# A change to a kernel

A Trainium2 kernel in Tile for eight cores. Each change is traced through the code before it is run; then its result is given, and at the end why.

## The inputs

From the reference program:

~~~python
kernel_name = 'mk_prb_d1_jaxref_r4_2ace6d'
_drawn_inputs = setup_float32
def setup_float32(seed: int=0):
    np.random.seed(seed)
    _w = jnp.asarray
    def _L0_attn_setup():
        import jax, jax.numpy as jnp
        import numpy as np
        HEADS = 16
        DIM_HEAD = 64
        SEG = 128
        P = 16
        def rmsnorm(x, g, eps=1e-06):
            var = jnp.mean(x * x, axis=-1, keepdims=True)
            return x * jax.lax.rsqrt(var + eps) * g
        key = jax.random.key(0)
        ks = jax.random.split(key, 6)
        B, S, D = (2, 1024, 256)
        inner = HEADS * DIM_HEAD
        return {'x': jax.random.normal(ks[0], (B, S, D), jnp.float32), 'gamma': jnp.ones((D,), jnp.float32), 'w_qkv': jax.random.normal(ks[1], (D, inner * 3), jnp.float32) * D ** (-0.5), 'w_out': jax.random.normal(ks[2], (inner, D), jnp.float32) * inner ** (-0.5), 'pm_k': jax.random.normal(ks[3], (HEADS, P, DIM_HEAD), jnp.float32) * 0.02, 'pm_v': jax.random.normal(ks[4], (HEADS, P, DIM_HEAD), jnp.float32) * 0.02}
    _L0_attn_in = _L0_attn_setup()
    def _L0_ffn_setup():
        import jax, jax.numpy as jnp
        import numpy as np
        B, T, D = (2, 256, 256)
        H, DK, K = (8, 128, 8)
        NKEYS = 64
        NEXP = NKEYS * NKEYS
        def _rmsnorm(x, w, eps=1e-06):
            inv = jax.lax.rsqrt(jnp.mean(x * x, axis=-1, keepdims=True) + eps)
            return x * inv * w
        key = jax.random.key(0)
        ks = jax.random.split(key, 5)
        return {'x': jax.random.normal(ks[0], (B, T, D), jnp.float32), 'w_q': jax.random.normal(ks[1], (H * 2 * DK, D), jnp.float32) * 0.02, 'keys': jax.random.normal(ks[2], (H, NKEYS, 2, DK), jnp.float32) * 0.02, 'expert_down': jax.random.normal(ks[3], (NEXP, D), jnp.float32) * 0.02, 'expert_up': jax.random.normal(ks[4], (NEXP, D), jnp.float32) * 0.02, 'norm_w': jnp.ones((D,), jnp.float32)}
    _L0_ffn_in = _L0_ffn_setup()
    _d = {'L0_attn_x': _L0_attn_in['x'], 'L0_attn_gamma': _L0_attn_in['gamma'], 'L0_attn_w_qkv': _L0_attn_in['w_qkv'], 'L0_attn_w_out': _L0_attn_in['w_out'], 'L0_attn_pm_k': _L0_attn_in['pm_k'], 'L0_attn_pm_v': _L0_attn_in['pm_v'], 'L0_ffn_w_q': _L0_ffn_in['w_q'], 'L0_ffn_keys': _L0_ffn_in['keys'], 'L0_ffn_expert_down': _L0_ffn_in['expert_down'], 'L0_ffn_expert_up': _L0_ffn_in['expert_up'], 'L0_ffn_norm_w': _L0_ffn_in['norm_w']}
    _x0 = _d['L0_attn_x']
    _d['L0_attn_x'] = jax.random.normal(jax.random.fold_in(jax.random.key(0), 1), (2, 2048, 256), dtype=_x0.dtype)
    del _x0
    return _d
def setup_float32(seed=0):
    import zlib
    import numpy as np
    out = dict(_drawn_inputs(seed))
    spreads = {'L0_attn_gamma': (1.0, 0.6), 'L0_ffn_norm_w': (1.0, 0.6)}
    factors = {'L0_attn_pm_k': 64.0,
     'L0_attn_pm_v': 200.0,
     'L0_ffn_w_q': 6.012,
     'L0_ffn_keys': 5.944,
     'L0_ffn_expert_down': 6.048,
     'L0_ffn_expert_up': 5.892,
     'L0_attn_w_qkv': 8.0,
     'L0_attn_w_out': 8.0}
    for name, (base, spread) in spreads.items():
        noise = np.random.default_rng([zlib.crc32(name.encode()), seed]).standard_normal(out[name].shape)
        drawn = base * np.exp(spread * noise) if base else spread * noise
        out[name] = jnp.asarray(drawn.astype(out[name].dtype))
    for name, factor in factors.items():
        out[name] = (out[name] * factor).astype(out[name].dtype)
    return out
def setup_inputs():
    return {k: jnp.asarray(v).astype(jnp.bfloat16) for k, v in setup_float32(0).items()}
~~~

## The kernel

This version passes the check below.

~~~python
import concourse.bass as bass
import concourse.tile as tile
from concourse import mybir
F32 = mybir.dt.float32
F16 = mybir.dt.float16
BF16 = mybir.dt.bfloat16
I32 = mybir.dt.int32
I16 = mybir.dt.int16
U16 = mybir.dt.uint16
ALU = mybir.AluOpType
ACT = mybir.ActivationFunctionType
AX = mybir.AxisListType
NEG = -1.0e30
TT = 4
def input_shard_spec():
    return {"L0_attn_x": ("core_a", ("core_b", "hbm"), None)}
def kernel(tc, ins, outs):
    nc = tc.nc
    x = ins["L0_attn_x"]
    out = outs[0]
    cp = tc.alloc_tile_pool(name="const", bufs=1)
    at = tc.alloc_tile_pool(name="at", bufs=1)
    dn = tc.alloc_tile_pool(name="dn", bufs=1, side="right")
    early = tc.alloc_tile_pool(name="early", bufs=1, side="right")
    ps = tc.alloc_tile_pool(name="ps", bufs=4, space=bass.MemoryType.PSUM)
    aux = tc.alloc_tile_pool(name="aux", bufs=2, space=bass.MemoryType.PSUM)
    def mm_bank():
        return ps.tile([128, 512], F32, tag="mm", name="mm", bufs=4)
    def tr_bank(shape, dt, name):
        return aux.tile(shape, dt, tag="tr", name=name, bufs=2)
    def o_bank(shape, name):
        return aux.tile(shape, F32, tag="o", name=name, bufs=2)
    x_sb = cp.tile([128, TT, 256], BF16, name="x_sb")
    nc.sync.dma_start(out=x_sb[:], in_=x[:, :, :].flatten_outer_dims().rearrange("(t p) d -> p t d", p=128))
    gam = cp.tile([128, 2], BF16, name="gam")
    nrm = cp.tile([128, 2], BF16, name="nrm")
    with nc.allow_non_contiguous_dma("tiny per-partition vectors"):
        nc.scalar.dma_start(out=gam[:], in_=ins["L0_attn_gamma"][:].rearrange("(c p) -> p c", p=128))
        nc.scalar.dma_start(out=nrm[:], in_=ins["L0_ffn_norm_w"][:].rearrange("(c p) -> p c", p=128))
    wqkv = at.tile([128, 2, 3072], BF16, name="wqkv")
    wsrc = ins["L0_attn_w_qkv"][:, :].rearrange("(c p) n -> p c n", p=128)
    def load_w(a, b):
        nc.sync.dma_start(out=wqkv[:, :, a:b], in_=wsrc[:, :, a:b])
    keysT = early.tile([128, 8, 64, 2], BF16, name="keysT")
    nc.sync.dma_start_transpose(out=keysT[:].rearrange("p h k s -> p (h k s)"), in_=ins["L0_ffn_keys"][:, :, :, :].rearrange("h k s d -> (h k s) d"))
    wq_sb = early.tile([128, 16, 256], BF16, name="wq_sb")
    for n in range(2):
        nc.sync.dma_start(out=wq_sb[:, 8 * n : 8 * n + 8, :], in_=ins["L0_ffn_w_q"][n * 1024 : (n + 1) * 1024, :].rearrange("(g p) d -> p g d", p=128))
    pmk_sb = cp.tile([128, 2, 2, 64], BF16, name="pmk_sb")
    pmv_sb = cp.tile([128, 2, 64], BF16, name="pmv_sb")
    pk = ins["L0_attn_pm_k"][:, :, :].rearrange("(g h) p d -> (h p) g d", g=2)
    pv = ins["L0_attn_pm_v"][:, :, :].rearrange("(g h) p d -> (h p) g d", g=2)
    for dup in range(2):
        nc.scalar.dma_start(out=pmk_sb[:, :, dup, :], in_=pk)
    nc.scalar.dma_start(out=pmv_sb[:], in_=pv)
    load_w(0, 512)
    load_w(1024, 1536)
    load_w(2048, 3072)
    load_w(512, 1024)
    load_w(1536, 2048)
    downT = dn.tile([128, 2, 4096], BF16, name="downT")
    for d in range(2):
        nc.sync.dma_start_transpose(out=downT[:, d, :], in_=ins["L0_ffn_expert_down"][:, d * 128 : (d + 1) * 128])
    wout = cp.tile([128, 8, 256], BF16, name="wout")
    nc.sync.dma_start(out=wout[:], in_=ins["L0_attn_w_out"][:, :].rearrange("(c p) d -> p c d", p=128))
    up_sb = cp.tile([128, 32, 256], BF16, name="up_sb")
    nc.sync.dma_start(out=up_sb[:], in_=ins["L0_ffn_expert_up"][:, :].rearrange("(r c) d -> r c d", c=32))
    def diag(dt, name):
        t = cp.tile([128, 128], dt, name=name)
        nc.gpsimd.memset(t[:], 0.0)
        nc.gpsimd.affine_select(out=t[:], in_=t[:], pattern=[[-1, 128]], compare_op=ALU.not_equal, fill=1.0, base=0, channel_multiplier=1)
        return t
    mhalf = cp.tile([128, TT], F32, name="mhalf")
    nc.gpsimd.memset(mhalf[:], -0.5)
    id32 = diag(F32, "id32")
    st = cp.tile([128, TT, 6], F32, name="st")
    mv = cp.tile([128, TT, 2], F32, name="mv")
    for t in range(TT):
        nc.vector.bn_stats(out=st[:, t, :], in_=x_sb[:, t, :])
        nc.vector.bn_aggr(out=mv[:, t, :], in_=st[:, t, :])
    ve = cp.tile([128, TT], F32, name="ve")
    dd = cp.tile([128, TT], F32, name="dd")
    rstd = cp.tile([128, TT], F32, name="rstd")
    nc.vector.tensor_scalar(out=ve[:], in0=mv[:, :, 1], scalar1=1e-5, scalar2=1e-6, op0=ALU.add, op1=ALU.mult)
    nc.vector.tensor_tensor(out=dd[:], in0=ve[:], in1=mv[:, :, 1], op=ALU.add)
    nc.gpsimd.tensor_tensor(out=rstd[:], in0=dd[:], in1=mhalf[:], op=ALU.pow)
    y = early.tile([128, TT, 256], F32, name="y")
    for t in range(TT):
        nc.vector.tensor_scalar(out=y[:, t, :], in0=x_sb[:, t, :], scalar1=mv[:, t, 0:1], scalar2=rstd[:, t : t + 1], op0=ALU.subtract, op1=ALU.mult)
    g32 = cp.tile([128, 2, 2], F32, name="g32")
    nc.vector.tensor_copy(out=g32[:, 0, :], in_=gam[:])
    nc.vector.tensor_copy(out=g32[:, 1, :], in_=nrm[:])
    hT = cp.tile([128, 2, 512], F16, name="hT")
    xT = cp.tile([128, 2, 512], F16, name="xT")
    for c in range(2):
        yp = mm_bank()
        for t in range(TT):
            nc.tensor.transpose(yp[:, t * 128 : (t + 1) * 128], y[:, t, c * 128 : (c + 1) * 128], id32[:])
        for g in range(2):
            nc.vector.tensor_scalar(out=xT[:, c, g * 256 : (g + 1) * 256].rearrange("p (h w q) -> p w h q", h=2, w=2), in0=yp[:, g * 256 : (g + 1) * 256].rearrange("p (w h q) -> p w h q", h=2, w=2),
                                    scalar1=g32[:, 1, c : c + 1], scalar2=None, op0=ALU.mult)
        nc.scalar.activation(out=hT[:, c, :], in_=yp[:], func=ACT.Copy, scale=g32[:, 0, c : c + 1])
    iota_k = early.tile([128, 8, 64], I32, name="iota_k")
    nc.gpsimd.iota(iota_k[:], pattern=[[0, 8], [1, 64]], base=0, channel_multiplier=0)
    idb = diag(BF16, "idb")
    pmkbd = cp.tile([128, 8, 2, 16], BF16, name="pmkbd")
    nc.gpsimd.memset(pmkbd[:], 0.0)
    maskr = cp.tile([128, 4, 128], BF16, name="maskr")
    nc.gpsimd.memset(maskr[:], 0.0)
    nc.gpsimd.affine_select(out=maskr[:], in_=maskr[:], pattern=[[0, 4], [-1, 128]], compare_op=ALU.is_ge, fill=NEG, base=0, channel_multiplier=1)
    V = at.tile([128, TT, 16, 65], BF16, name="V")
    nc.gpsimd.memset(V[:, :, :, 64:65], 1.0)
    blk = cp.tile([128, 8], F32, name="blk")
    pmvbd = cp.tile([128, 2, 8, 65], BF16, name="pmvbd")
    iota16 = cp.tile([128, 16, 128], I16, name="iota16")
    def late_constants():
        nc.gpsimd.memset(blk[:], 1.0)
        nc.gpsimd.affine_select(out=blk[:], in_=blk[:], pattern=[[-16, 8]], compare_op=ALU.is_ge, fill=0.0, base=0, channel_multiplier=1)
        nc.gpsimd.affine_select(out=blk[:], in_=blk[:], pattern=[[16, 8]], compare_op=ALU.is_ge, fill=0.0, base=15, channel_multiplier=-1)
        nc.gpsimd.tensor_copy(out=pmvbd[:, 0, :, 64], in_=blk[:])
        nc.gpsimd.tensor_copy(out=pmvbd[:, 1, :, 64], in_=blk[:])
        for h in range(8):
            nc.gpsimd.tensor_scalar(out=pmvbd[:, :, h, 0:64], in0=pmv_sb[:], scalar1=blk[:, h : h + 1], scalar2=None, op0=ALU.mult)
        nc.gpsimd.iota(iota16[:], pattern=[[1, 16], [0, 128]], base=0, channel_multiplier=0)
    M = early.tile([128, 2, 1024], F16, name="M")
    def key_matrix():
        for n in range(2):
            for c in range(2):
                mp = mm_bank()
                for g in range(8):
                    hs = n * 8 + g
                    nc.tensor.matmul(mp[:, g * 64 : (g + 1) * 64], lhsT=wq_sb[:, hs, c * 128 : (c + 1) * 128], rhs=keysT[:, hs // 2, :, hs % 2], start=True, stop=True)
                nc.scalar.copy(out=M[:, c, n * 512 : (n + 1) * 512], in_=mp[:])
    fin = cp.tile([128, TT, 64], F32, name="fin")
    xnat = xT[:].rearrange("p c (g h w q) -> p c g w h q", g=2, w=2, h=2)
    r16 = cp.tile([128, 256], I16, name="r16")
    r16x = cp.tile([128, 8, 256], I16, name="r16x")
    c16x = cp.tile([128, 2, 256], I16, name="c16x")
    fsb = cp.tile([128, 256], BF16, name="fsb")
    def topk(t):
        sk = early.tile([128, 16, 64], I32, name="sk", bufs=2)
        v = early.tile([128, 8, 2, 8], F32, name="v", bufs=2)
        for n in range(2):
            sp = mm_bank()
            for c in range(2):
                nc.tensor.matmul(sp[:], lhsT=xT[:, c, t * 128 : (t + 1) * 128], rhs=M[:, c, n * 512 : (n + 1) * 512], start=c == 0, stop=c == 1)
            nc.vector.scalar_tensor_tensor(
                out=sk[:, n * 8 : (n + 1) * 8, :].rearrange("p a b -> p (a b)"), in0=sp[:].bitcast(I32), scalar=-64,
                in1=iota_k[:].rearrange("p a b -> p (a b)"), op0=ALU.bitwise_and, op1=ALU.bitwise_or)
            for hs in range(n * 8, n * 8 + 8):
                nc.vector.max(out=v[:, hs // 2, hs % 2, :], in_=sk[:, hs, :].bitcast(F32))
            yield
        ii = early.tile([128, 8, 2, 8], I32, name="ii", bufs=2)
        nc.vector.tensor_single_scalar(out=ii[:].rearrange("p a b c -> p (a b c)"), in_=v[:].rearrange("p a b c -> p (a b c)").bitcast(I32), scalar=63, op=ALU.bitwise_and)
        i1 = early.tile([128, 8, 8], F32, name="i1", bufs=2)
        nc.gpsimd.tensor_scalar(out=i1[:], in0=ii[:, :, 0, :], scalar1=64.0, scalar2=8192.0, op0=ALU.mult, op1=ALU.add)
        i2 = early.tile([128, 8, 8], F32, name="i2", bufs=2)
        nc.gpsimd.tensor_copy(out=i2[:], in_=ii[:, :, 1, :])
        cand = early.tile([128, 8, 28], F32, name="cand", bufs=2)
        ee = early.tile([128, 8, 28], F32, name="ee", bufs=2)
        for (eng, o, a, b) in ((nc.gpsimd, cand, v[:, :, 0, :], v[:, :, 1, :]), (nc.gpsimd, ee, i1[:], i2[:])):
            eng.tensor_tensor(out=o[:, :, 0:16].rearrange("p h (a b) -> p h a b", a=2), in0=a[:, :, 0:2].unsqueeze(3).to_broadcast([128, 8, 2, 8]),
                              in1=b.unsqueeze(2).to_broadcast([128, 8, 2, 8]), op=ALU.add)
            eng.tensor_tensor(out=o[:, :, 16:28].rearrange("p h (a b) -> p h a b", a=6), in0=a[:, :, 2:8].unsqueeze(3).to_broadcast([128, 8, 6, 2]),
                              in1=b[:, :, 0:2].unsqueeze(2).to_broadcast([128, 8, 6, 2]), op=ALU.add)
        top = early.tile([128, 8, 8], F32, name="top", bufs=2)
        for h in range(8):
            nc.vector.max(out=top[:, h, :], in_=cand[:, h, :])
        yield
        key = early.tile([128, 8, 28, 2], U16, name="key", bufs=2)
        nc.gpsimd.tensor_scalar(out=key[:, :, :, 0].bitcast(BF16), in0=cand[:], scalar1=0.0, scalar2=None, op0=ALU.max)
        ge = early.tile([128, 8, 28], F32, name="ge", bufs=2)
        nc.vector.tensor_tensor(out=ge[:], in0=cand[:], in1=top[:, :, 7:8].to_broadcast([128, 8, 28]), op=ALU.is_ge)
        nc.gpsimd.tensor_tensor(out=key[:, :, :, 1], in0=ge[:], in1=ee[:], op=ALU.mult)
        yield
        for h in range(8):
            nc.vector.max(out=fin[:, t, h * 8 : (h + 1) * 8], in_=key[:, h, :, :].rearrange("p a b -> p (a b)").bitcast(F32))
        if t % 2 == 1:
            g = t // 2
            fp = tr_bank([128, 128], F32, "fp")
            nc.tensor.transpose(fp[:], fin[:, 2 * g : 2 * g + 2, :].rearrange("p t k -> p (t k)"), id32[:])
            pair = fp[:].bitcast(U16).rearrange("p (u two) -> p u two", two=2)
            sl = slice(g * 128, (g + 1) * 128)
            nc.vector.tensor_scalar(out=r16[:, sl].bitcast(U16), in0=pair[:, :, 1], scalar1=5, scalar2=127, op0=ALU.logical_shift_right, op1=ALU.bitwise_and)
            nc.vector.tensor_single_scalar(out=c16x[:, 0, sl].bitcast(U16), in_=pair[:, :, 1], scalar=31, op=ALU.bitwise_and)
            nc.vector.tensor_copy(out=fsb[:, sl], in_=pair[:, :, 0].bitcast(BF16))
            nc.gpsimd.tensor_single_scalar(out=c16x[:, 1, sl], in_=c16x[:, 0, sl], scalar=-16.0, op=ALU.add)
            for i in range(8):
                nc.gpsimd.tensor_single_scalar(out=r16x[:, i, sl], in_=r16[:, sl], scalar=-16.0 * i, op=ALU.add)
        yield
    G = cp.tile([128, 32, 512], BF16, name="G")
    B = [cp.tile([128, 32, 128], BF16, name=f"B{g}") for g in range(2)]
    y_sb = cp.tile([128, TT, 256], BF16, name="y_sb")
    A = [None, None]
    dview = downT[:].rearrange("p d (r c) -> p d c r", c=32)
    def activations(g):
        sl = slice(g * 256, (g + 1) * 256)
        for cp_ in range(16):
            dp = mm_bank()
            for c2 in range(2):
                for d in range(2):
                    nc.tensor.matmul(dp[:, c2 * 256 : (c2 + 1) * 256], lhsT=dview[:, d, 2 * cp_ + c2, :], rhs=xnat[:, d, g], start=d == 0, stop=d == 1)
            nc.scalar.activation(out=G[:, 2 * cp_ : 2 * cp_ + 2, sl], in_=dp[:].rearrange("p (c t) -> p c t", c=2), func=ACT.Gelu)
            yield
    def onehots_b(g):
        sl = slice(g * 128, (g + 1) * 128)
        for i in range(2):
            csl = slice(16 * i, 16 * i + 16)
            nc.vector.tensor_tensor(out=B[g][:, csl, :], in0=c16x[:, i : i + 1, sl].to_broadcast([128, 16, 128]), in1=iota16[:], op=ALU.is_equal)
            nc.vector.tensor_tensor(out=B[g][:, csl, :], in0=B[g][:, csl, :], in1=fsb[:, sl].unsqueeze(1).to_broadcast([128, 16, 128]), op=ALU.mult)
            yield
    def onehots_a(g):
        sl = slice(g * 128, (g + 1) * 128)
        for i in range(8):
            nc.vector.tensor_tensor(out=A[g][:, 16 * i : 16 * i + 16, :], in0=r16x[:, i : i + 1, sl].to_broadcast([128, 16, 128]), in1=iota16[:], op=ALU.is_equal)
            yield
    def select(g, pool, ubs):
        for ub in ubs:
            w16 = pool.tile([128, 2, 32, 16], BF16, name="w16", bufs=2)
            wb = [mm_bank(), mm_bank()]
            for u in range(16):
                for h in range(2):
                    psl = slice(h * 64, h * 64 + 64)
                    nc.tensor.matmul(wb[h][:, u * 32 : (u + 1) * 32], lhsT=A[g][psl, :, ub * 16 + u], rhs=B[g][psl, :, ub * 16 + u], start=True, stop=True)
            for h in range(2):
                nc.scalar.copy(out=w16[:, h].rearrange("p c u -> p u c"), in_=wb[h][:].rearrange("p (u c) -> p u c", u=16))
            gh = G[:].rearrange("p c (w h q) -> p w h c q", w=TT, h=2)[:, g * 2 + ub // 4, :, :, (ub % 4) * 16 : (ub % 4) * 16 + 16]
            nc.vector.tensor_tensor(out=gh, in0=w16[:], in1=gh, op=ALU.mult)
            yield
    def chain(*gens):
        for x_ in gens:
            yield from x_
    def drain(gen, n=1000):
        for _ in range(n):
            if next(gen, "end") == "end":
                return
    OT = cp.tile([128, 8, 512], BF16, name="OT")
    def values():
        for t in range(TT):
            for n in range(2):
                vp = mm_bank()
                for c in range(2):
                    nc.tensor.matmul(vp[:], lhsT=hT[:, c, t * 128 : (t + 1) * 128], rhs=wqkv[:, c, 2048 + n * 512 : 2048 + (n + 1) * 512], start=c == 0, stop=c == 1)
                nc.scalar.copy(out=V[:, t, n * 8 : (n + 1) * 8, 0:64], in_=vp[:].rearrange("p (h d) -> p h d", d=64))
    def attention(g, fill, n1, n2):
        pmS = at.tile([128, 4, 4, 2, 16], F32, name="pmS")
        mx = at.tile([128, 4, 4, 2], F32, name="mx", bufs=2)
        nm_ = at.tile([128, 4, 4, 2], F32, name="nm", bufs=2)
        PT = []
        for j in range(4):
            hp = g * 4 + j
            qp = mm_bank()
            for c in range(2):
                nc.tensor.matmul(qp[:], lhsT=wqkv[:, c, hp * 128 : (hp + 1) * 128], rhs=hT[:, c, :], start=c == 0, stop=c == 1)
            q = at.tile([128, 512], F16, name="q", bufs=2)
            nc.scalar.copy(out=q[:], in_=qp[:])
            kp = mm_bank()
            for c in range(2):
                nc.tensor.matmul(kp[:], lhsT=wqkv[:, c, 1024 + hp * 128 : 1024 + (hp + 1) * 128], rhs=hT[:, c, :], start=c == 0, stop=c == 1)
            k = at.tile([128, 512], F16, name="k", bufs=2)
            nc.scalar.copy(out=k[:], in_=kp[:])
            pmp = o_bank([128, 4, 2, 16], "pmp")
            for w in range(TT):
                nc.tensor.matmul(pmp[:, w].rearrange("p a b -> p (a b)"), lhsT=q[:, w * 128 : (w + 1) * 128], rhs=pmkbd[:, hp, :, :].rearrange("p a b -> p (a b)"), start=True, stop=True)
            nc.scalar.copy(out=pmS[:, j].rearrange("p a b c -> p (a b c)"), in_=pmp[:].rearrange("p a b c -> p (a b c)"))
            nc.vector.tensor_reduce(out=mx[:, j], in_=pmp[:], axis=AX.X, op=ALU.max)
            mm = at.tile([128, 4, 2], F32, name="mmx", bufs=2)
            sbs = [mm_bank(), mm_bank()]
            for h2 in range(2):
                nc.tensor.matmul(sbs[h2][:], lhsT=idb[:], rhs=maskr[:].rearrange("p a b -> p (a b)"), start=True, stop=False)
            for w in range(TT):
                wsl = slice(w * 128, (w + 1) * 128)
                for h2 in range(2):
                    psl = slice(h2 * 64, h2 * 64 + 64)
                    nc.tensor.matmul(sbs[h2][:, wsl], lhsT=q[psl, wsl], rhs=k[psl, wsl], start=False, stop=w == TT - 1)
            for h2 in range(2):
                nc.vector.tensor_reduce(out=mm[:, :, h2], in_=sbs[h2][:].rearrange("p (w k) -> p w k", w=4), axis=AX.X, op=ALU.max)
            nc.vector.tensor_tensor(out=mx[:, j], in0=mx[:, j], in1=mm[:], op=ALU.max)
            nc.vector.tensor_single_scalar(out=nm_[:, j], in_=mx[:, j], scalar=-0.125, op=ALU.mult)
            P = at.tile([128, 4, 2, 128], BF16, name="P", bufs=2)
            tp = tr_bank([128, 4, 2, 128], BF16, "tpp")
            for h2 in range(2):
                for w in range(TT):
                    nc.scalar.activation(out=P[:, w, h2, :], in_=sbs[h2][:, w * 128 : (w + 1) * 128], func=ACT.Exp, bias=nm_[:, j, w, h2 : h2 + 1], scale=0.125)
                    nc.tensor.transpose(tp[:, w, h2, :], P[:, w, h2, :], idb[:])
            pt_ = at.tile([128, 4, 2, 128], BF16, tag=f"PT{j}", name=f"PT{j}")
            nc.scalar.copy(out=pt_[:], in_=tp[:])
            PT.append(pt_)
            drain(fill, n1)
        if g == 0:
            values()
        nc.vector.tensor_tensor(out=pmS[:].rearrange("p a b c d -> p (a b c) d"), in0=pmS[:].rearrange("p a b c d -> p (a b c) d"),
                                in1=mx[:].rearrange("p a b c -> p (a b c)").unsqueeze(2).to_broadcast([128, 32, 16]), op=ALU.subtract)
        Pp = at.tile([128, 4, 4, 32], BF16, name="Pp")
        nc.scalar.activation(out=Pp[:].rearrange("p w j x -> p j w x"), in_=pmS[:].rearrange("p j w a b -> p j w (a b)"), func=ACT.Exp, scale=0.125)
        tp = tr_bank([128, 4, 128], BF16, "tpm")
        for w in range(TT):
            nc.tensor.transpose(tp[:, w, :], Pp[:, w, :, :].rearrange("p j x -> p (j x)"), idb[:])
        PpT = at.tile([128, 512], BF16, name="PpT", bufs=2)
        nc.scalar.copy(out=PpT[:], in_=tp[:].rearrange("p a b -> p (a b)"))
        for jj in range(2):
            O = at.tile([128, 4, 2, 128], BF16, name="O", bufs=1)
            for j2 in range(2):
                j = jj * 2 + j2
                hp = g * 4 + j
                for wh in range(2):
                    ob = o_bank([128, 2, 2, 65], "ob")
                    for w2 in range(2):
                        w = wh * 2 + w2
                        nc.tensor.matmul(ob[:, w2, :, :].rearrange("p h e -> p (h e)"), lhsT=PpT[:, w * 128 : (w + 1) * 128],
                                         rhs=pmvbd[:, g, 2 * j : 2 * j + 2, :].rearrange("p h e -> p (h e)"), start=w2 == 0, stop=False)
                    for w2 in range(2):
                        w = wh * 2 + w2
                        for h2 in range(2):
                            nc.tensor.matmul(ob[:, w2, h2, :], lhsT=PT[j][:, w, h2, :], rhs=V[:, w, hp * 2 + h2, :], start=False, stop=w2 == 1 and h2 == 1)
                    rz = at.tile([128, 2, 2], F32, name="rz", bufs=2)
                    nc.vector.reciprocal(out=rz[:], in_=ob[:, :, :, 64])
                    nc.vector.tensor_tensor(out=O[:, wh * 2 : wh * 2 + 2, j2, :].rearrange("p w (h d) -> p w h d", h=2), in0=ob[:, :, :, 0:64],
                                            in1=rz[:].unsqueeze(3).to_broadcast([128, 2, 2, 64]), op=ALU.mult)
                drain(fill, n2)
            tp = tr_bank([128, 2, 4, 128], BF16, "tpo")
            for j2 in range(2):
                for w in range(TT):
                    nc.tensor.transpose(tp[:, j2, w, :], O[:, w, j2, :], idb[:])
            nc.scalar.copy(out=OT[:, g * 4 + jj * 2 : g * 4 + jj * 2 + 2, :].rearrange("p j n -> p (j n)"), in_=tp[:].rearrange("p j w n -> p (j w n)"))
    key_matrix()
    for g in range(2):
        kp2 = tr_bank([128, 128], BF16, "kp2")
        nc.tensor.transpose(kp2[:], pmk_sb[:, g, :, :].rearrange("p a d -> p (a d)"), idb[:])
        kv = kp2[:].rearrange("p (j h q) -> p j h q", j=4, h=2)
        for h2 in range(2):
            psl = slice(h2 * 64, h2 * 64 + 64)
            nc.scalar.copy(out=pmkbd[psl, g * 4 : g * 4 + 4, h2, :], in_=kv[psl, :, h2, :])
    tk = chain(topk(0), topk(1), topk(2), topk(3))
    drain(tk, 2)
    late_constants()
    attention(0, tk, 3, 2)
    drain(tk)
    early.release()
    a0 = tc.alloc_tile_pool(name="a0", bufs=1, side="right", reuse_waits="tile")
    A[0] = a0.tile([128, 128, 128], BF16, name="A0")
    drain(activations(0))
    work = chain(onehots_b(0), onehots_a(0), select(0, a0, range(8)), onehots_b(1))
    drain(work, 4)
    attention(1, work, 3, 2)
    at.release()
    aux.release()
    a1 = tc.alloc_tile_pool(name="a1", bufs=1, reuse_waits="tile")
    pf = tc.alloc_tile_pool(name="pf", bufs=1, space=bass.MemoryType.PSUM, reuse_waits="tile")
    acc = [pf.tile([128, 256], F32, tag=f"acc{t}", name=f"acc{t}") for t in range(TT)]
    A[1] = a1.tile([128, 128, 128], BF16, name="A1")
    every = a1.tile([128, 8, TT, 256], BF16, name="every")
    def proj(t):
        for hp in range(8):
            nc.tensor.matmul(acc[t][:], lhsT=OT[:, hp, t * 128 : (t + 1) * 128], rhs=wout[:, hp, :], start=hp == 0, stop=False)
    def combine(t):
        for c in range(32):
            nc.tensor.matmul(acc[t][:], lhsT=G[:, c, t * 128 : (t + 1) * 128], rhs=up_sb[:, c, :], start=False, stop=c == 31)
        nc.vector.tensor_tensor(out=y_sb[:, t, :], in0=acc[t][:], in1=x_sb[:, t, :], op=ALU.add)
    drain(work)
    drain(onehots_a(1))
    drain(activations(1))
    for t in range(TT):
        proj(t)
    drain(select(1, a0, range(4)))
    combine(0)
    combine(1)
    drain(select(1, a0, range(4, 8)))
    combine(2)
    combine(3)
    dst = out[:, :, :].flatten_outer_dims().rearrange("(r t p) d -> p r t d", r=8, t=TT)
    with tc.collective(replica_groups=[list(range(8))], shared_outs=[every[:]], sems=TT) as cc:
        for t in range(TT):
            cc.remote_dma_broadcast_einops(every[:, :, t, :], y_sb[:, t, :], remote_sem=cc.sems[t], repeat="R p d -> S p R d")
        for t in range(TT):
            cc.wait_inc(cc.sems[t], 16, acquire=[every[:, :, t, :]])
    for t in range(TT):
        nc.sync.dma_start(out=dst[:, :, t, :], in_=every[:, :, t, :])
    a0.release()
    a1.release()
    dn.release()
    pf.release()
    ps.release()
    cp.release()
~~~

## The check

Each version is built for the chip and then run in the instruction-level simulator with its race detector on. The run must end, and the outputs must be finite and agree with the reference within bounds. A version can fail by a data race, a semaphore race, a deadlock, NaN or inf, wrong values, a read of memory that it has not written, or a refusal by the build. The simulator fills memory that was never written with NaN and refuses most reads of bytes that still belong to an earlier tile. Tile gives a tile its slot at its first write; tiles of one tag take their slots in the order in which the code first writes them, while other ready work may be reordered; a deadlock over slots is found when the kernel is built.

## Change 1, to the kernel above

~~~diff
--- before.py
+++ after.py
@@ -20,7 +20,7 @@
     out = outs[0]
     cp = tc.alloc_tile_pool(name="const", bufs=1)
     at = tc.alloc_tile_pool(name="at", bufs=1)
-    dn = tc.alloc_tile_pool(name="dn", bufs=1, side="right")
+    lw = tc.alloc_tile_pool(name="lw", bufs=1)
     early = tc.alloc_tile_pool(name="early", bufs=1, side="right")
     ps = tc.alloc_tile_pool(name="ps", bufs=4, space=bass.MemoryType.PSUM)
     aux = tc.alloc_tile_pool(name="aux", bufs=2, space=bass.MemoryType.PSUM)
@@ -37,7 +37,7 @@
     with nc.allow_non_contiguous_dma("tiny per-partition vectors"):
         nc.scalar.dma_start(out=gam[:], in_=ins["L0_attn_gamma"][:].rearrange("(c p) -> p c", p=128))
         nc.scalar.dma_start(out=nrm[:], in_=ins["L0_ffn_norm_w"][:].rearrange("(c p) -> p c", p=128))
-    wqkv = at.tile([128, 2, 3072], BF16, name="wqkv")
+    wqkv = lw.tile([128, 2, 3072], BF16, name="wqkv")
     wsrc = ins["L0_attn_w_qkv"][:, :].rearrange("(c p) n -> p c n", p=128)
     def load_w(a, b):
         nc.sync.dma_start(out=wqkv[:, :, a:b], in_=wsrc[:, :, a:b])
@@ -55,16 +55,17 @@
     nc.scalar.dma_start(out=pmv_sb[:], in_=pv)
     load_w(0, 512)
     load_w(1024, 1536)
+    downT = lw.tile([128, 2, 4096], BF16, name="downT")
+    for n in range(2):
+        for d in range(2):
+            nc.sync.dma_start_transpose(out=downT[:, d, n * 2048 : (n + 1) * 2048], in_=ins["L0_ffn_expert_down"][n * 2048 : (n + 1) * 2048, d * 128 : (d + 1) * 128])
     load_w(2048, 3072)
     load_w(512, 1024)
     load_w(1536, 2048)
-    downT = dn.tile([128, 2, 4096], BF16, name="downT")
-    for d in range(2):
-        nc.sync.dma_start_transpose(out=downT[:, d, :], in_=ins["L0_ffn_expert_down"][:, d * 128 : (d + 1) * 128])
     wout = cp.tile([128, 8, 256], BF16, name="wout")
     nc.sync.dma_start(out=wout[:], in_=ins["L0_attn_w_out"][:, :].rearrange("(c p) d -> p c d", p=128))
     up_sb = cp.tile([128, 32, 256], BF16, name="up_sb")
-    nc.sync.dma_start(out=up_sb[:], in_=ins["L0_ffn_expert_up"][:, :].rearrange("(r c) d -> r c d", c=32))
+    nc.sync.dma_start(out=up_sb[:], in_=ins["L0_ffn_expert_up"][:, :].rearrange("(c r) d -> r c d", r=128))
     def diag(dt, name):
         t = cp.tile([128, 128], dt, name=name)
         nc.gpsimd.memset(t[:], 0.0)
@@ -134,7 +135,6 @@
     fin = cp.tile([128, TT, 64], F32, name="fin")
     xnat = xT[:].rearrange("p c (g h w q) -> p c g w h q", g=2, w=2, h=2)
     r16 = cp.tile([128, 256], I16, name="r16")
-    r16x = cp.tile([128, 8, 256], I16, name="r16x")
     c16x = cp.tile([128, 2, 256], I16, name="c16x")
     fsb = cp.tile([128, 256], BF16, name="fsb")
     def topk(t):
@@ -158,7 +158,7 @@
         nc.gpsimd.tensor_copy(out=i2[:], in_=ii[:, :, 1, :])
         cand = early.tile([128, 8, 28], F32, name="cand", bufs=2)
         ee = early.tile([128, 8, 28], F32, name="ee", bufs=2)
-        for (eng, o, a, b) in ((nc.gpsimd, cand, v[:, :, 0, :], v[:, :, 1, :]), (nc.gpsimd, ee, i1[:], i2[:])):
+        for (eng, o, a, b) in ((nc.vector, cand, v[:, :, 0, :], v[:, :, 1, :]), (nc.gpsimd, ee, i1[:], i2[:])):
             eng.tensor_tensor(out=o[:, :, 0:16].rearrange("p h (a b) -> p h a b", a=2), in0=a[:, :, 0:2].unsqueeze(3).to_broadcast([128, 8, 2, 8]),
                               in1=b.unsqueeze(2).to_broadcast([128, 8, 2, 8]), op=ALU.add)
             eng.tensor_tensor(out=o[:, :, 16:28].rearrange("p h (a b) -> p h a b", a=6), in0=a[:, :, 2:8].unsqueeze(3).to_broadcast([128, 8, 6, 2]),
@@ -181,18 +181,16 @@
             nc.tensor.transpose(fp[:], fin[:, 2 * g : 2 * g + 2, :].rearrange("p t k -> p (t k)"), id32[:])
             pair = fp[:].bitcast(U16).rearrange("p (u two) -> p u two", two=2)
             sl = slice(g * 128, (g + 1) * 128)
-            nc.vector.tensor_scalar(out=r16[:, sl].bitcast(U16), in0=pair[:, :, 1], scalar1=5, scalar2=127, op0=ALU.logical_shift_right, op1=ALU.bitwise_and)
-            nc.vector.tensor_single_scalar(out=c16x[:, 0, sl].bitcast(U16), in_=pair[:, :, 1], scalar=31, op=ALU.bitwise_and)
+            nc.vector.tensor_scalar(out=c16x[:, 0, sl].bitcast(U16), in0=pair[:, :, 1], scalar1=7, scalar2=31, op0=ALU.logical_shift_right, op1=ALU.bitwise_and)
+            nc.vector.tensor_single_scalar(out=r16[:, sl].bitcast(U16), in_=pair[:, :, 1], scalar=127, op=ALU.bitwise_and)
             nc.vector.tensor_copy(out=fsb[:, sl], in_=pair[:, :, 0].bitcast(BF16))
             nc.gpsimd.tensor_single_scalar(out=c16x[:, 1, sl], in_=c16x[:, 0, sl], scalar=-16.0, op=ALU.add)
-            for i in range(8):
-                nc.gpsimd.tensor_single_scalar(out=r16x[:, i, sl], in_=r16[:, sl], scalar=-16.0 * i, op=ALU.add)
         yield
     G = cp.tile([128, 32, 512], BF16, name="G")
     B = [cp.tile([128, 32, 128], BF16, name=f"B{g}") for g in range(2)]
     y_sb = cp.tile([128, TT, 256], BF16, name="y_sb")
     A = [None, None]
-    dview = downT[:].rearrange("p d (r c) -> p d c r", c=32)
+    dview = downT[:].rearrange("p d (c r) -> p d c r", c=32)
     def activations(g):
         sl = slice(g * 256, (g + 1) * 256)
         for cp_ in range(16):
@@ -207,12 +205,17 @@
         for i in range(2):
             csl = slice(16 * i, 16 * i + 16)
             nc.vector.tensor_tensor(out=B[g][:, csl, :], in0=c16x[:, i : i + 1, sl].to_broadcast([128, 16, 128]), in1=iota16[:], op=ALU.is_equal)
-            nc.vector.tensor_tensor(out=B[g][:, csl, :], in0=B[g][:, csl, :], in1=fsb[:, sl].unsqueeze(1).to_broadcast([128, 16, 128]), op=ALU.mult)
+            for n in range(4):
+                csl = slice(16 * i + 4 * n, 16 * i + 4 * n + 4)
+                nc.gpsimd.tensor_tensor(out=B[g][:, csl, :], in0=B[g][:, csl, :], in1=fsb[:, sl].unsqueeze(1).to_broadcast([128, 4, 128]), op=ALU.mult)
             yield
     def onehots_a(g):
         sl = slice(g * 128, (g + 1) * 128)
+        r16x = cp.tile([128, 8, 128], I16, name="r16x")
         for i in range(8):
-            nc.vector.tensor_tensor(out=A[g][:, 16 * i : 16 * i + 16, :], in0=r16x[:, i : i + 1, sl].to_broadcast([128, 16, 128]), in1=iota16[:], op=ALU.is_equal)
+            nc.gpsimd.tensor_single_scalar(out=r16x[:, i], in_=r16[:, sl], scalar=-16.0 * i, op=ALU.add)
+        for i in range(8):
+            nc.vector.tensor_tensor(out=A[g][:, 16 * i : 16 * i + 16, :], in0=r16x[:, i : i + 1].to_broadcast([128, 16, 128]), in1=iota16[:], op=ALU.is_equal)
             yield
     def select(g, pool, ubs):
         for ub in ubs:
@@ -242,23 +245,23 @@
                 for c in range(2):
                     nc.tensor.matmul(vp[:], lhsT=hT[:, c, t * 128 : (t + 1) * 128], rhs=wqkv[:, c, 2048 + n * 512 : 2048 + (n + 1) * 512], start=c == 0, stop=c == 1)
                 nc.scalar.copy(out=V[:, t, n * 8 : (n + 1) * 8, 0:64], in_=vp[:].rearrange("p (h d) -> p h d", d=64))
-    def attention(g, fill, n1, n2):
+    def project(hp):
+        both = []
+        for o, nm in ((0, "q"), (1024, "k")):
+            pp = mm_bank()
+            for c in range(2):
+                nc.tensor.matmul(pp[:], lhsT=wqkv[:, c, o + hp * 128 : o + (hp + 1) * 128], rhs=hT[:, c, :], start=c == 0, stop=c == 1)
+            both.append(at.tile([128, 512], F16, name=nm, bufs=4))
+            nc.scalar.copy(out=both[-1][:], in_=pp[:])
+        return both
+    def attention(g, extra=None):
         pmS = at.tile([128, 4, 4, 2, 16], F32, name="pmS")
         mx = at.tile([128, 4, 4, 2], F32, name="mx", bufs=2)
         nm_ = at.tile([128, 4, 4, 2], F32, name="nm", bufs=2)
         PT = []
         for j in range(4):
             hp = g * 4 + j
-            qp = mm_bank()
-            for c in range(2):
-                nc.tensor.matmul(qp[:], lhsT=wqkv[:, c, hp * 128 : (hp + 1) * 128], rhs=hT[:, c, :], start=c == 0, stop=c == 1)
-            q = at.tile([128, 512], F16, name="q", bufs=2)
-            nc.scalar.copy(out=q[:], in_=qp[:])
-            kp = mm_bank()
-            for c in range(2):
-                nc.tensor.matmul(kp[:], lhsT=wqkv[:, c, 1024 + hp * 128 : 1024 + (hp + 1) * 128], rhs=hT[:, c, :], start=c == 0, stop=c == 1)
-            k = at.tile([128, 512], F16, name="k", bufs=2)
-            nc.scalar.copy(out=k[:], in_=kp[:])
+            q, k = project(hp)
             pmp = o_bank([128, 4, 2, 16], "pmp")
             for w in range(TT):
                 nc.tensor.matmul(pmp[:, w].rearrange("p a b -> p (a b)"), lhsT=q[:, w * 128 : (w + 1) * 128], rhs=pmkbd[:, hp, :, :].rearrange("p a b -> p (a b)"), start=True, stop=True)
@@ -286,7 +289,8 @@
             pt_ = at.tile([128, 4, 2, 128], BF16, tag=f"PT{j}", name=f"PT{j}")
             nc.scalar.copy(out=pt_[:], in_=tp[:])
             PT.append(pt_)
-            drain(fill, n1)
+            if extra:
+                extra(j)
         if g == 0:
             values()
         nc.vector.tensor_tensor(out=pmS[:].rearrange("p a b c d -> p (a b c) d"), in0=pmS[:].rearrange("p a b c d -> p (a b c) d"),
@@ -317,7 +321,6 @@
                     nc.vector.reciprocal(out=rz[:], in_=ob[:, :, :, 64])
                     nc.vector.tensor_tensor(out=O[:, wh * 2 : wh * 2 + 2, j2, :].rearrange("p w (h d) -> p w h d", h=2), in0=ob[:, :, :, 0:64],
                                             in1=rz[:].unsqueeze(3).to_broadcast([128, 2, 2, 64]), op=ALU.mult)
-                drain(fill, n2)
             tp = tr_bank([128, 2, 4, 128], BF16, "tpo")
             for j2 in range(2):
                 for w in range(TT):
@@ -334,22 +337,27 @@
     tk = chain(topk(0), topk(1), topk(2), topk(3))
     drain(tk, 2)
     late_constants()
-    attention(0, tk, 3, 2)
+    def extra(j):
+        drain(tk, 3)
+        if j == 1:
+            drain(activations(0))
+    attention(0, extra)
     drain(tk)
     early.release()
     a0 = tc.alloc_tile_pool(name="a0", bufs=1, side="right", reuse_waits="tile")
     A[0] = a0.tile([128, 128, 128], BF16, name="A0")
-    drain(activations(0))
-    work = chain(onehots_b(0), onehots_a(0), select(0, a0, range(8)), onehots_b(1))
-    drain(work, 4)
-    attention(1, work, 3, 2)
-    at.release()
+    hot = chain(onehots_b(0), onehots_a(0), onehots_b(1))
+    for _ in activations(1):
+        drain(hot, 1)
+    attention(1)
+    lw.release()
+    a1 = tc.alloc_tile_pool(name="a1", bufs=1, reuse_waits="tile")
+    A[1] = a1.tile([128, 128, 128], BF16, name="A1")
+    drain(select(0, a1, range(8)))
+    drain(onehots_a(1))
     aux.release()
-    a1 = tc.alloc_tile_pool(name="a1", bufs=1, reuse_waits="tile")
     pf = tc.alloc_tile_pool(name="pf", bufs=1, space=bass.MemoryType.PSUM, reuse_waits="tile")
     acc = [pf.tile([128, 256], F32, tag=f"acc{t}", name=f"acc{t}") for t in range(TT)]
-    A[1] = a1.tile([128, 128, 128], BF16, name="A1")
-    every = a1.tile([128, 8, TT, 256], BF16, name="every")
     def proj(t):
         for hp in range(8):
             nc.tensor.matmul(acc[t][:], lhsT=OT[:, hp, t * 128 : (t + 1) * 128], rhs=wout[:, hp, :], start=hp == 0, stop=False)
@@ -357,17 +365,14 @@
         for c in range(32):
             nc.tensor.matmul(acc[t][:], lhsT=G[:, c, t * 128 : (t + 1) * 128], rhs=up_sb[:, c, :], start=False, stop=c == 31)
         nc.vector.tensor_tensor(out=y_sb[:, t, :], in0=acc[t][:], in1=x_sb[:, t, :], op=ALU.add)
-    drain(work)
-    drain(onehots_a(1))
-    drain(activations(1))
+    for t in range(2):
+        drain(select(1, a1, range(4 * t, 4 * t + 4)))
     for t in range(TT):
         proj(t)
-    drain(select(1, a0, range(4)))
-    combine(0)
-    combine(1)
-    drain(select(1, a0, range(4, 8)))
-    combine(2)
-    combine(3)
+        combine(t)
+    a0.release()
+    gx = tc.alloc_tile_pool(name="gx", bufs=1, side="right", reuse_waits="tile")
+    every = gx.tile([128, 8, TT, 256], BF16, name="every")
     dst = out[:, :, :].flatten_outer_dims().rearrange("(r t p) d -> p r t d", r=8, t=TT)
     with tc.collective(replica_groups=[list(range(8))], shared_outs=[every[:]], sems=TT) as cc:
         for t in range(TT):
@@ -376,9 +381,9 @@
             cc.wait_inc(cc.sems[t], 16, acquire=[every[:, :, t, :]])
     for t in range(TT):
         nc.sync.dma_start(out=dst[:, :, t, :], in_=every[:, :, t, :])
-    a0.release()
+    gx.release()
     a1.release()
-    dn.release()
+    at.release()
     pf.release()
     ps.release()
     cp.release()
~~~

### Trace

1. The hunks in order.
   - Pool `dn` goes. `lw` (left, above `at`) takes `wqkv` and `downT`.
   - `downT` loads as four 2048-row transposes on sync, before the last three `load_w` calls.
   - `up_sb` becomes `"(c r) d -> r c d"`.
   - The `cp` tile `r16x` leaves the top level.
   - The `cand` sums move to `nc.vector`.
   - `c16x` takes `>>7 & 31` and `r16` takes `& 127`; `dview` becomes `(c r)`.
   - `onehots_b` multiplies on gpsimd in quarters.
   - `onehots_a` makes `r16x` of [128, 8, 128] itself.
   - `project` replaces the inline q and k, `bufs=4`.
   - `attention` takes `extra`; `activations(0)` runs at j=1 and `activations(1)` before `attention(1)`.
   - `lw.release()` precedes `a1`; `select` uses `a1`.
   - `a0.release()` precedes `gx`, which holds `every`.

2. Do the expert numbers still agree on every side? `ee` is 64·i1 + 8192 + i2 = 8192 + e, with e from 0 to 4095. (8192+e)>>7 is 64 + (e>>7), and `& 31` drops the 64. For e=0 that gives c=0, r=0; e=2100 gives c=16, r=52; e=4095 gives c=31, r=127. `dview` with `(c r)`, c=32, reads column 128c+r, and `up_sb` puts row 128c+r at partition r, chunk c. In `select`, the output partition is the `A` row (r) and the column is c; G has r on partitions and c as its first free index. All four sides use e = 128c + r.

3. Are all bytes of `downT` written? For n=0 and 1 and both d, slices 0:2048 and 2048:4096 are filled from matching rows. Each source is 2048 × 128 of bf16. The Trainium skill's DMA page asks for a 2-byte dtype, partitions in multiples of 16 and an HWDGE issuer; sync is one, and it issues all of this kernel's transposes. Covered, with one transposing stream.

4. Is `cand` legal on VectorE? Output and inputs are fp32 in SBUF, with three free dims (8, 2, 8) and (8, 6, 2) and zero steps for broadcasts. `v` comes from the `max` calls of both n trips before the sums. `top` and `key` read `cand` later, under tracked dependencies. It closes on operands all in SBUF.

5. Does the gpsimd multiply cover `B`? For i=0, n=0..3 gives chunks 0:4 to 12:16; for i=1, 16:20 to 28:32. The inner `csl` overwrites the outer name, but the outer use has already happened and the next i resets it. The in-place output equals `in0` exactly, both in SBUF. `is_equal` on VectorE writes the same bytes first, a read after write that Tile orders. No PSUM operand reaches gpsimd.

6. Who writes `r16x`? `onehots_a(g)` writes [:, i] for i=0..7 from `r16[:, sl]` before the compares. With r=52, i=3 gives 52−48=4, which matches `iota16` row 4, so A row 52 is 1; other i give values outside 0..15. The one slot serves g=0 and then g=1. The g=1 writes wait for the g=0 compares, which come from `hot` before `attention(1)`; none of those compares waits on `onehots_a(1)`, so no slot cycle.

7. Are generators drained fully? `hot` has 2 + 8 + 2 = 12 yields; `activations(1)` has 16 trips, so trip 13 ends it. `tk` has 20 yields: 2 early, 3 at each of four j, and 6 in `drain(tk)` before `early.release()`. `c16x`, `fsb` and `r16` are thus complete for both g before `hot`.

8. Could the q and k tiles collide, since `both.append(at.tile(..., name=nm))` assigns no variable? The tiles `B0` and `B1` come from a list comprehension in a `bufs=1` pool and live together, so the name tells them apart; "q" and "k" likewise. Each `project` fills two banks and the copies free them; then `sbs` takes two of the four. `activations(0)` at j=1 starts after `PT1` is issued and holds one bank at a time. It reads `downT` and `xT`, both already written.

9. Does space hold? The `cp` total, small tiles rounded to 32 bytes, is about 100,768, with `r16x` now 2,048. `at` is about 36,608: V 8,320, pmS 2,048, mx and nm 512, q and k 8,192, P 4,096, PT 8,192, Pp 1,024, PpT 2,048, O 2,048, the rest 128. `lw` is 12,288 + 16,384 = 28,672. `early` is 39,424, so the first peak is 205,472. After `lw.release()`, `a1` is 32,768 + 2·2,048 = 36,864 and `a0` 32,768: 100,768 + 36,608 + 36,864 + 32,768 = 207,008. The Trainium skill's SBUF page gives about 208 KiB usable, leaving about 5,800. With `gx` at 16,384 in place of `a0`, less is held.

10. Do pool stacks nest? Left goes cp, at, lw; `lw` is released on top, then `a1` opens; the end releases `a1`, `at`, `cp`. Right goes early, a0, gx, each released before the next opens. In PSUM, `aux` (4 banks) is released after its last user, `attention(1)`, and `pf` takes 4 beside the 4 of `ps`.

11. Can a reused byte still be live? `a1` starts where `wqkv` and `downT` were, and may reach about 800 bytes into the former `early`. The first write there is `w16` in `select(0)`. The last readers are `project` of `attention(1)` and `activations(1)`, both issued earlier; `reuse_waits="tile"` waits on tiles. A[1] is written later still, in `onehots_a(1)`.

12. `every` now lies on A0's bytes, and peers write it. Could a peer write while this core's `select(0)` reads A0? `every` is declared in `shared_outs`, and `gx` carries the tile waits, so readiness to peers depends on A0's accessors. The unchanged `wait_inc(..., 16, acquire=...)` then orders the four output DMAs.

13. Does accumulation still hold? Both halves of `select(1)` precede all `proj`/`combine` pairs. Each `acc[t]` has its own bank and one group: `start` at hp=0, `stop` at c=31. By the Trainium skill's PSUM page a start clears its own bank × quadrants only, so acc[1]'s start leaves acc[0] alone.

14. Nothing found fails on any schedule. The tightest point is the 207,008-byte total; the riskiest access is the peers' write into `every` over A0, closed by `gx = tc.alloc_tile_pool(..., reuse_waits="tile")` with `shared_outs=[every[:]]`. The forecast is a pass, with some doubt left on space and pool reuse.

Verdict before the run: it passes the check (chance of passing: 83 in 100).

### Result

The version passed the check.

## Why change 1 passed

A near version read memory that it had not written, or went out of bounds:

~~~text
concourse.bass_interp.WorkerFailure: Worker process crashed during simulation: 1 (exit code 1), 2 (exit code 1), 3 (exit code 1), 4 (exit code 1), 5 (exit code 1), 6 (exit code 1), 7 (exit code 1), 8 (exit code 1)
Worker 1 raised RuntimeError: Attempt to read data for sbuf tensor G_214 (id: 41) accessed memory that's partially uninitialized
(The other workers' errors are in this exception's `raised`, and on stderr.)
~~~

From that version to this one (the hunks that bear on the fault; 12 others are left out):

~~~diff
--- before.py
+++ after.py
@@ -259,5 +255,5 @@
             nc.scalar.copy(out=both[-1][:], in_=pp[:])
         return both
-    def attention(g, fill, n1, n2, QK=None):
+    def attention(g, extra=None):
         pmS = at.tile([128, 4, 4, 2, 16], F32, name="pmS")
         mx = at.tile([128, 4, 4, 2], F32, name="mx", bufs=2)
@@ -294,5 +290,6 @@
             nc.scalar.copy(out=pt_[:], in_=tp[:])
             PT.append(pt_)
-            drain(fill, n1)
+            if extra:
+                extra(j)
         if g == 0:
             values()
@@ -342,40 +338,37 @@
     drain(tk, 2)
     late_constants()
-    attention(0, tk, 3, 2)
+    def extra(j):
+        drain(tk, 3)
+        if j == 1:
+            drain(activations(0))
+    attention(0, extra)
     drain(tk)
     early.release()
     a0 = tc.alloc_tile_pool(name="a0", bufs=1, side="right", reuse_waits="tile")
     A[0] = a0.tile([128, 128, 128], BF16, name="A0")
-    QK = [project(4 + j) for j in range(4)]
-    for _ in zip(activations(0), chain(onehots_b(0), onehots_a(0))):
-        pass
-    drain(activations(1))
+    hot = chain(onehots_b(0), onehots_a(0), onehots_b(1))
+    for _ in activations(1):
+        drain(hot, 1)
+    attention(1)
     lw.release()
-    aux.release()
-    ps.release()
     a1 = tc.alloc_tile_pool(name="a1", bufs=1, reuse_waits="tile")
     A[1] = a1.tile([128, 128, 128], BF16, name="A1")
-    pc = tc.alloc_tile_pool(name="pc", bufs=1, space=bass.MemoryType.PSUM, reuse_waits="tile")
-    late.append(pc)
-    acc = [pc.tile([128, 256], F32, tag=f"acc{t}", name=f"acc{t}") for t in range(2)]
+    drain(select(0, a1, range(8)))
+    drain(onehots_a(1))
+    aux.release()
+    pf = tc.alloc_tile_pool(name="pf", bufs=1, space=bass.MemoryType.PSUM, reuse_waits="tile")
+    acc = [pf.tile([128, 256], F32, tag=f"acc{t}", name=f"acc{t}") for t in range(TT)]
     def proj(t):
         for hp in range(8):
-            nc.tensor.matmul(acc[t][:], lhsT=OT[:, hp, t * 128 : (t + 1) * 128], rhs=wout[:, hp, :], start=False, stop=hp == 7)
-        nc.vector.tensor_tensor(out=y_sb[:, t, :], in0=acc[t][:], in1=x_sb[:, t, :], op=ALU.add)
+            nc.tensor.matmul(acc[t][:], lhsT=OT[:, hp, t * 128 : (t + 1) * 128], rhs=wout[:, hp, :], start=hp == 0, stop=False)
     def combine(t):
         for c in range(32):
-            nc.tensor.matmul(acc[t][:], lhsT=G[:, c, t * 128 : (t + 1) * 128], rhs=up_sb[:, c, :], start=c == 0, stop=False)
-            if c % 16 == 15:
-                yield
-    work = chain(onehots_b(1), select(0, a1, range(8)), onehots_a(1), combine(0), combine(1), select(1, a1, range(8)))
-    drain(work, 2)
-    attention(1, work, 4, 3, QK)
-    drain(work)
-    acc += [s_bank()[:, 0:256], s_bank()[:, 0:256]]
-    proj(0)
-    proj(1)
-    for t in (2, 3):
-        drain(combine(t))
+            nc.tensor.matmul(acc[t][:], lhsT=G[:, c, t * 128 : (t + 1) * 128], rhs=up_sb[:, c, :], start=False, stop=c == 31)
+        nc.vector.tensor_tensor(out=y_sb[:, t, :], in0=acc[t][:], in1=x_sb[:, t, :], op=ALU.add)
+    for t in range(2):
+        drain(select(1, a1, range(4 * t, 4 * t + 4)))
+    for t in range(TT):
         proj(t)
+        combine(t)
     a0.release()
     gx = tc.alloc_tile_pool(name="gx", bufs=1, side="right", reuse_waits="tile")
~~~

The place that could most easily have broken is the write coverage of `G`. Before `select(0, a1, range(8))` runs, every one of the 32 chunks must be written for columns 0:256, because `gh` spans all chunks from its first trip.

The near version drove the writer with `for _ in zip(activations(0), chain(onehots_b(0), onehots_a(0)))`. By Python's rule, `zip` stops at its shortest argument. The chain yields 2 + 8 = 10 times and `activations(0)` yields 16. `zip` pulls `activations(0)` first, so its eleventh trip runs before the chain ends. Trips 0 to 10 write chunks 0 to 21; chunks 22 to 31 of columns 0:256 stay unwritten. The message says that `G_214` is partially uninitialized. It does not name the reader; the multiply in `select`, whose `in1=gh`, is likely.

The passing version runs `activations(0)` to its end with `drain(activations(0))` inside `extra`, called through `extra(j)` at j equal to 1. For the second half, `for _ in activations(1): drain(hot, 1)` is driven by the longer generator: all 16 trips run, and `hot` with its 12 yields runs out at trip 13 without stopping the loop. The message is the check's refusal of a read of memory that was not written.

The trace in hindsight. The forecast was right. Step 7 decided most of it: 12 yields of `hot` against 16 trips, and 2 + 12 + 6 = 20 for `tk`. It did not ask whether `activations(0)` covers `G`, the near version's fault; step 8 places that call but counts no trips. The byte sums of step 9 recount correctly.

Step 8 is false in "holds one bank at a time": each trip takes one bank, but `bufs=4` lets up to four `dp` banks be live.

Step 12's readiness claim rested on a guess about the collective, and step 11 on the meaning of `reuse_waits="tile"`. The pass settles pool reuse and the write to `every` for the simulator only; the chip is not run.

To carry over. When a change interleaves two generators that write a buffer, count the yields of each and check which one ends the loop, then compare the trips run with the chunks that the first reader spans.
